# A change to a kernel

A Trainium2 kernel in raw Bass. Each change is traced through the code before it is run; then its result is given, and at the end why.

## The inputs

From the reference program:

~~~python
kernel_name = 'mk_decoder_postln_d2_seqx_r8_577a51'
~~~

The reference program's inputs, by name, type and shape:

~~~text
x: float32 [8, 256, 128]
ctx_1024: float32 [8, 512, 128]
L0_attn_ln_att_g: float32 [128]
L0_attn_ln_att_b: float32 [128]
L0_attn_ln_ffn_g: float32 [128]
L0_attn_ln_ffn_b: float32 [128]
L0_attn_att_time_decay: float32 [128]
L0_attn_att_time_first: float32 [128]
L0_attn_att_mix_k: float32 [128]
L0_attn_att_mix_v: float32 [128]
L0_attn_att_mix_r: float32 [128]
L0_attn_att_wk: float32 [128, 128]
L0_attn_att_wv: float32 [128, 128]
L0_attn_att_wr: float32 [128, 128]
L0_attn_att_wo: float32 [128, 128]
L0_attn_ffn_mix_k: float32 [128]
L0_attn_ffn_mix_r: float32 [128]
L0_attn_ffn_wk: float32 [128, 512]
L0_attn_ffn_wv: float32 [512, 128]
L0_attn_ffn_wr: float32 [128, 128]
L0_xattn_q_w: float32 [128, 128]
L0_xattn_k_w: float32 [128, 128]
L0_xattn_norm_w: float32 [128]
L0_xattn_gate_w: float32 [128, 128]
L0_xattn_gate_b: float32 [128]
L0_ffn_Wr: float32 [8, 128]
L0_ffn_W1: float32 [8, 128, 512]
L0_ffn_b1: float32 [8, 512]
L0_ffn_Wo: float32 [512, 128]
L0_ffn_bo: float32 [128]
L0_ffn_gamma: float32 [128]
L0_ffn_beta: float32 [128]
L1_attn_W_attn: float32 [128, 384]
L1_attn_b_attn: float32 [384]
L1_attn_W_proj: float32 [128, 128]
L1_attn_b_proj: float32 [128]
L1_xattn_Wq: float32 [1024, 128]
L1_xattn_bq: float32 [1024]
L1_xattn_Wk: float32 [1024, 128]
L1_xattn_bk: float32 [1024]
L1_xattn_Wv: float32 [1024, 128]
L1_xattn_bv: float32 [1024]
L1_xattn_Wo: float32 [128, 1024]
L1_ffn_Wr: float32 [128, 8]
L1_ffn_br: float32 [8]
L1_ffn_W1: float32 [8, 128, 512]
L1_ffn_b1: float32 [8, 512]
L1_ffn_W2: float32 [8, 512, 128]
L1_ffn_b2: float32 [8, 128]
~~~

## The kernel

This version passes the check below. Parts that the changes do not touch are left out, as marked.

~~~python
from contextlib import ExitStack
import concourse.bass as bass
from concourse import mybir
F32 = mybir.dt.float32
BF16 = mybir.dt.bfloat16
U32 = mybir.dt.uint32
ALU = mybir.AluOpType
ACT = mybir.ActivationFunctionType
AX = mybir.AxisListType
P = 128
D = 128
BATCH, SEQ, CTX = 8, 256, 512
GROUP = 2
ITERS = BATCH // GROUP
TOK = GROUP * SEQ
TT = TOK // P
QT = SEQ // P
# ... lines 18 to 28 left out
XH, DK = 16, 64
PAIRS = XH // 2
# ... lines 31 to 60 left out
):
    with ExitStack() as stack:
        def sb(name, shape, dt=F32):
            return stack.enter_context(nc.sbuf_tensor(name, shape, dt))
        def semaphore(name):
            return stack.enter_context(nc.semaphore(name))
# ... lines 67 to 81 left out
        xwT = sb("xwT", [P, 4, PAIRS, D])
# ... lines 83 to 99 left out
        before = sb("before", [P, P], BF16)
# ... lines 101 to 139 left out
        X1 = sb("X1", [P, TT, D])
# ... lines 141 to 167 left out
        cross_inv = sb("cross_inv", [P, 2, 8])
# ... lines 169 to 194 left out
        VQ = (X1[:, :, :], Y[:, :, :], O[:, :, :], OT[:, :].rearrange("p (t d) -> p t d", t=TT))
        cprob, cprobT = cross_c(4, CTX), cross_c(4, CTX)
        QTs = cross_c(2, TOK)
        CTs = cross_c(2, TOK)
# ... lines 199 to 241 left out
        ps = stack.enter_context(nc.psum_tensor("ps", [P, 8, 512], F32))
# ... lines 243 to 246 left out
        def seqs(i):
# ... lines 248 to 271 left out
        att_ps = semaphore("att_ps")
        kf_ps, kf_relu, kf_ready = semaphore("kf_ps"), semaphore("kf_relu"), semaphore("kf_ready")
        rf_ps, rf_ready, ffn_ps = semaphore("rf_ps"), semaphore("rf_ready"), semaphore("ffn_ps")
        LAYERS = 5
        layer_done, out_ready = semaphore("layer_done"), semaphore("out_ready")
        xT_ps, xT_ready = semaphore("xT_ps"), semaphore("xT_ready")
        ctxT_ps, ctxT_ready = semaphore("ctxT_ps"), semaphore("ctxT_ready")
        ssq_ready, rms_ready, nhat_ready = semaphore("ssq_ready"), semaphore("rms_ready"), semaphore("nhat_ready")
        xw_ready = semaphore("xw_ready")
        ntok_ready, nT_ps, nT_ready = semaphore("ntok_ready"), semaphore("nT_ps"), semaphore("nT_ready")
        gate_ps, gate_sum, alpha_ready = semaphore("gate_ps"), semaphore("gate_sum"), semaphore("alpha_ready")
        qp_ps, qp_ready = semaphore("qp_ps"), semaphore("qp_ready")
        lg_ps, lg_max, lg_exp = semaphore("lg_ps"), semaphore("lg_max"), semaphore("lg_exp")
        pT_ps, pT_ready, av_ps = semaphore("pT_ps"), semaphore("pT_ready"), semaphore("av_ps")
        route_ps, onehot_ready = semaphore("route_ps"), semaphore("onehot_ready")
        ohT_ps, ohT_ready = semaphore("ohT_ps"), semaphore("ohT_ready")
        pick_ps, xe_ready = semaphore("pick_ps"), semaphore("xe_ready")
        pre_ps, inter_ready, moe_ps = semaphore("pre_ps"), semaphore("inter_ready"), semaphore("moe_ps")
        qkv_ps, qk_ready, v_ready = semaphore("qkv_ps"), semaphore("qk_ready"), semaphore("v_ready")
        km_first, km_ready = semaphore("km_first"), semaphore("km_ready")
        far_keys_ready, far_ps, far_ready = (semaphore(n) for n in ("far_keys_ready", "far_ps", "far_ready"))
        s_ps, s_arg, s_exp = (semaphore(n) for n in ("s_ps", "s_arg", "s_exp"))
        sT_ps, sT_ready = semaphore("sT_ps"), semaphore("sT_ready")
        xg_ready, g_arg, g_exp = (semaphore(n) for n in ("xg_ready", "g_arg", "g_exp"))
        gT_ps, gT_ready = semaphore("gT_ps"), semaphore("gT_ready")
        vq_ready, so_ps, base_ready = semaphore("vq_ready"), semaphore("so_ps"), semaphore("base_ready")
        oT_ready, proj_ps = semaphore("oT_ready"), semaphore("proj_ps")
        NS = 2 * TT
        q_ps, k_ps, vx_ps = semaphore("q_ps"), semaphore("k_ps"), semaphore("vx_ps")
        q_ready, k_ready = semaphore("q_ready"), semaphore("k_ready")
        vx_ready = semaphore("vx_ready")
        c_ps, c_max, c_exp = (semaphore(n) for n in ("c_ps", "c_max", "c_exp"))
        cT_ps, cT_even, cT_odd = semaphore("cT_ps"), semaphore("cT_even"), semaphore("cT_odd")
        o_ps, context_ready = semaphore("o_ps"), semaphore("context_ready")
        wo_ps, wo_added = semaphore("wo_ps"), semaphore("wo_added")
        r1_ps, e1_arg, e1_exp = semaphore("r1_ps"), semaphore("e1_arg"), semaphore("e1_exp")
        two_hot, pos_ps, disp_ready = semaphore("two_hot"), semaphore("pos_ps"), semaphore("disp_ready")
        comb_ready, combT_ps, combT_ready = semaphore("comb_ready"), semaphore("combT_ps"), semaphore("combT_ready")
        xb_ps, xb_ready = semaphore("xb_ps"), semaphore("xb_ready")
        hid_ps, hid_ready = semaphore("hid_ps"), semaphore("hid_ready")
        y_ps, y_ready = semaphore("y_ps"), semaphore("y_ready")
        ysl_ps, ysl_ready, comb_ps = semaphore("ysl_ps"), semaphore("ysl_ready"), semaphore("comb_ps")
        def one_row(v):
            return v.rearrange("(a n) -> a n", a=1)
        def half(w, n):
            return w.rearrange("(t p) n -> p t n", p=P)
        loads = [
            (qw[:, :], q_w), (kw[:, :], k_w), (gw_raw[:, :], gate_w), (wr0_raw[:, :], m0_wr),
            (xw_raw[:, 0, :, :], half(x1_wq, D)), (xw_raw[:, 1, :, :], half(x1_wk, D)),
            (xw_raw[:, 2, :, :], half(x1_wv, D)),
            (xw_raw[:, 3, :, :], x1_wo.rearrange("p (j f) -> p j f", f=P)),
        ]
        layer_loads = [
            (w1a[:, :, :], m0_w1.rearrange("e c h -> c e h")), (wo0[:, :, :], half(m0_wo, D)),
            (wattn[:, :], a1_w), (wproj[:, :], a1_wp), (wr1[:, :], m1_wr),
            (w1b[:, :, :], m1_w1.rearrange("e c h -> c e h")),
        ] + [(w2b[:, e, :, :], half(m1_w2[e, :, :], D)) for e in range(E)]
        first_rows = []
        for row, v in ((R_LNG, ln_att_g), (R_LNB, ln_att_b), (R_FLNG, ln_ffn_g), (R_FLNB, ln_ffn_b),
                       (R_DECAY, time_decay), (R_FIRST, time_first), (R_MK, mix_k), (R_MV, mix_v),
                       (R_MR, mix_r), (R_FMK, ffn_mix_k), (R_FMR, ffn_mix_r), (R_NORMW, norm_w)):
            first_rows.append((col_rows[row:row + 1, :], one_row(v)))
        N_FIRST = len(first_rows)
        mix_loads = [(wk[:, :], att_wk), (wv[:, :], att_wv), (wr[:, :], att_wr)]
        rec_loads = [
            (col_rows[R_BATT:R_BATT + 2, :], a1_b[0:2 * D].rearrange("(j p) -> j p", p=P)),
            (col_rows[R_BQ:R_BQ + PAIRS, :], x1_bq.rearrange("(j p) -> j p", p=P)),
            (col_rows[R_BK:R_BK + PAIRS, :], x1_bk.rearrange("(j p) -> j p", p=P)),
            (col_rows[R_B1:R_B1 + E * HT, :], m1_b1.rearrange("e (h p) -> (e h) p", p=P)),
# ... lines 341 to 350 left out
        for w in range(4):
            for g in range(0, PAIRS, 4):
                weight_turns.append(([xw_raw[:, w, g + i, :] for i in range(4)], xwT[:, w, g:g + 4, :]))
# ... lines 354 to 380 left out
            for dst, src in mix_loads:
                sp.dma_start(dst, src).then_inc(mix_loaded, 16)
            for dst, src in rec_loads:
                sp.dma_start(dst, src).then_inc(rec_loaded, 16)
            for dst, src in loads:
                sp.dma_start(dst, src).then_inc(weights_loaded, 16)
            load_ctx(0)
            sp.dma_start(b1_rest, m0_b1).then_inc(b1_loaded, 16)
            for dst, src in layer_loads:
                sp.dma_start(dst, src).then_inc(layers_loaded, 16)
            sp.wait_ge(b1_split, 1)
            sp.dma_start(b1_parts[E:2 * E, :], b1_mid[:, :]).then_inc(b1_placed, 16)
            sp.dma_start(b1_parts[2 * E:3 * E, :], b1_low[:, :]).then_inc(b1_placed, 16)
            with sp.Fori(0, ITERS - 1) as it:
                sp.wait_ge(o_ps, it * (PAIRS * GROUP) + GROUP)
                load_x(it + 1)
                sp.wait_ge(o_ps, it * (PAIRS * GROUP) + 4 * GROUP)
                load_ctx(it + 1)
                store(it)
            store(ITERS - 1)
            sp.wait_ge(out_stored, 16 * ITERS + 1)
        @block.tensor
        def _(pe):
            def keep_awake(b, count):
                for _ in range(count):
                    pe.transpose(ps[:, b, 2 * P:3 * P], ident[:, :], ident[:, :])
            def turn_seq(src, b, seq):
                for t in range(seq * QT, (seq + 1) * QT):
                    last = pe.transpose(ps[:, b, t * P:(t + 1) * P], src[:, t, :], ident[:, :])
                return last
            def turn(src, b):
# ... lines 412 to 421 stand in the diff
                pe.wait_ge(xT_ready, (it * LAYERS + n - 1) * GROUP + seq + 1)
            def token_major(b, lhs, w):
                for t in range(TT):
                    last = pe.matmul(ps[:, b, t * D:(t + 1) * D], lhs[:, t * P:(t + 1) * P], w, start=True, stop=True)
                return last
            def token_major_seq(b, lhs, w, seq):
                for t in range(seq * QT, (seq + 1) * QT):
                    last = pe.matmul(ps[:, b, t * D:(t + 1) * D], lhs[:, t * P:(t + 1) * P], w, start=True, stop=True)
                return last
            def set_up(n):
                if n >= SETUP_BANKS:
                    pe.wait_ge(wT_sb, n - SETUP_BANKS + 1)
                b, i = n % SETUP_BANKS, n - N_TURNS
                if n < N_TURNS:
                    for g, src in enumerate(weight_turns[n][0]):
                        k = src.shape[0]
                        last = pe.transpose(ps[:, b, g * P:g * P + k], src, ident[0:k, 0:k])
                elif i == 0:
                    last = pe.matmul(ps[:, b, 0:D], qw[:, :], kw[:, :], start=True, stop=True)
                elif n == N_SETUP - 1:
                    pe.wait_ge(cols_ready, 4)
                    for j in range(PAIRS):
                        last = pe.matmul(ps[:, b, 0:D], xbv_wide[:, j, :], xwT[:, 3, j, :], start=(j == 0),
                                         stop=(j == PAIRS - 1))
                else:
                    row = broadcast_rows[i - 1][0]
                    last = pe.matmul(ps[:, b, 0:row.shape[1]], ones[0:1, :], row, start=True, stop=True)
                last.then_inc(wT_ps, 1)
            pe.wait_ge(ident_ready, 1)
            keep_awake(5, 20)
            pe.wait_ge(rows_loaded, 16 * len(first_rows))
# ... lines 453 to 464 left out
            def rec_project(n, i, b):
                z, w = ((zk, wk), (zv, wv), (zr, wr))[i]
                if i == 0:
                    pe.wait_ge(mix_ready, n * 3 + 1)
                else:
                    pe.wait_ge(vr_mix_ready, n * 2 + i)
                pe.matmul(bank(b), w[:, :], z[:, :, :], start=True, stop=True).then_inc(kvr_ps, 1)
# ... lines 472 to 510 left out
            def first_recurrent(n):
# ... lines 512 to 519 left out
                keep_awake(5, 26)
# ... lines 521 to 523 left out
                keep_awake(5, 14)
# ... lines 525 to 533 left out
                keep_awake(3, 8)
# ... lines 535 to 541 left out
            def memory(it):
                for seq in range(GROUP):
                    project_k(6, 1 + seq, seq)
                turn_x(it, 1)
# ... lines 546 to 550 left out
                keep_awake(1, 5)
# ... lines 552 to 614 left out
            def mixture_top1(it):
                turn_x(it, 2)
# ... lines 617 to 677 left out
            def project_q(it, j, b):
                pe.matmul(bank(b), xwT[:, 0, j, :], XT[:, :], start=True, stop=True).then_inc(q_ps, 1)
            def project_k(j, b, seq):
                pe.matmul(bank(b), xwT[:, 1, j, :], ctxT[:, seq * CTX:(seq + 1) * CTX], start=True, stop=True)\
                    .then_inc(k_ps, 1)
            def project_v(j, b, seq):
                for k in range(KT):
                    c = seq * KT + k
                    last = pe.matmul(ps[:, b, k * P:(k + 1) * P], ctxT[:, c * P:(c + 1) * P], xwT[:, 2, j, :],
# ... lines 687 to 692 left out
            def sparse_attention(it):
                turn_x(it, 3)
# ... lines 695 to 722 left out
                def scores(u):
# ... lines 724 to 729 left out
                    for s in (2 * (u % 2), 2 * (u % 2) + 1):
                        r = slice(s * SW, (s + 1) * SW)
# ... lines 732 to 734 left out
                def turn_probs(u):
# ... lines 736 to 740 left out
                    for i in range(2 * QUAD):
                        for w in range(2):
                            r = slice(w * DK, (w + 1) * DK)
                            last = pe.transpose(ps[:, 4 + w, i * DK:(i + 1) * DK], SP_[u % 2][r, i, :], ident[r, r])
# ... lines 745 to 755 left out
                def values(n, parts=(0, P)):
# ... lines 757 to 764 left out
                    for c in parts:
                        for i in range(QUAD):
                            for s in range(STRIPS):
                                r = slice(s * SW, (s + 1) * SW)
# ... lines 769 to 790 left out
                keep_awake(5, 5)
# ... lines 792 to 818 left out
            def cross_attention(it, more_groups=True):
                turn_x(it, 4)
                def scores(j, t):
                    if t == 0:
                        pe.wait_ge(q_ready, it * PAIRS + j + 1)
                    for h in range(2):
                        r = slice(h * DK, (h + 1) * DK)
                        pe.matmul(bank(2 * (t % 2) + h), QTs[r, j % 2, t * P:(t + 1) * P], keys_of(j, t // QT)[r, :],
                                  start=True, stop=True).then_inc(c_ps, 1)
                def turn_probs(j, t):
                    for h in range(2):
                        pe.wait_ge(c_exp, it * (NS * PAIRS) + j * NS + 2 * t + h + 1)
                        if h == 0:
                            if t == 0 and j >= 2:
                                pe.wait_ge(wo_added, it * (PAIRS - 1) + j - 1)
                            if t or j:
                                pe.wait_ge(cT_even, it * (TT * PAIRS) + j * TT + t)
                                pe.wait_ge(cT_odd, it * (TT * PAIRS) + j * TT + t)
                            else:
                                keys_read(it, 3, 1)
                        for k in range(KT):
                            for u in range(2):
                                r = slice(u * DK, (u + 1) * DK)
                                o = (h * KT + k) * DK
                                last = pe.transpose(ps[:, 4 + u, o:o + DK], cprob[r, 2 * (t % 2) + h, k * P:(k + 1) * P],
                                                    ident[r, r])
                        last.then_inc(cT_ps, 1)
                def turned_read(j, n):
                    for copied in (cT_even, cT_odd):
                        pe.wait_ge(copied, it * (TT * PAIRS) + j * TT + n)
                def values(j, seq):
                    if seq:
                        pe.wait_ge(context_ready, it * (PAIRS * GROUP) + j * GROUP + 1)
                    elif j:
                        pe.wait_ge(context_ready, it * (PAIRS * GROUP) + j * GROUP)
                    turned_read(j, (seq + 1) * QT)
                    for k in range(KT):
                        for h in range(2):
                            r = slice(h * DK, (h + 1) * DK)
                            o = (h * KT + k) * DK
                            last = pe.matmul(ps[r, 6, seq * SEQ:(seq + 1) * SEQ], values_of(j, seq)[:, k, r],
                                             cprobT[:, :, o:o + DK], start=(k == 0), stop=(k == KT - 1))
                    last.then_inc(o_ps, 1)
                def project_out(j, seqs, b):
                    pe.wait_ge(context_ready, it * (PAIRS * GROUP) + j * GROUP + seqs[-1] + 1)
                    for t in range(seqs[0] * QT, (seqs[-1] + 1) * QT):
                        for h in range(2):
                            r = slice(h * DK, (h + 1) * DK)
# ... lines 867 to 877 stand in the diff
                    if t == 1 and j == 0:
                        queries_read(0)
                        project_q(it, 1, 7)
                    if t == 2 and j == 2 and more_groups:
                        queries_read(3)
                        rec_turn(it + 1, 1, 7)
                    if t == 2 and j in (3, 4) and more_groups:
                        queries_read(j + 1)
                        rec_project(it + 1, j - 3, 7)
                    if t == 3 and 0 < j < PAIRS - 1:
                        turned_read(j, TT)
                        project_out(j - 1, range(GROUP), 4)
                    if t == 3 and j + 2 < PAIRS:
                        queries_read(j + 1)
                        if j == 2 and more_groups:
                            pe.wait_ge(hT_ready, (it + 1) * 2 + 1)
# ... lines 894 to 902 stand in the diff
                    r = slice(seq * SEQ, (seq + 1) * SEQ)
                    last = pe.matmul(ps[:, 7, r], xwT[:, 0, 0, :], XT[:, r], start=True, stop=True)
                last.then_inc(q_ps, 1)
                project_v(3, 6, 1)
                keys_read(it, 0, 1)
                scores(0, 0)
                values_read(it, 3, 1)
                scores(0, 1)
                for j in range(PAIRS):
                    for t in range(TT):
                        turn_probs(j, t)
                        beside_turns(j, t)
                        if t + 2 < TT:
                            scores(j, t + 2)
                        elif j + 1 < PAIRS:
                            scores(j + 1, t + 2 - TT)
                        beside_scores(j, t)
# ... lines 920 to 928 stand in the diff
                        turned_x_read(it, 5, t // QT)
                    last = pe.matmul(ps[:, 1, t * E:(t + 1) * E], XT[:, t * P:(t + 1) * P], wr1[:, :],
                                     start=True, stop=True)
                last.then_inc(r1_ps, 1)
                if more:
                    turn_ctx(it + 1, 5)
                    keep_awake(4, 4)
                    for seq in range(GROUP):
                        pe.wait_ge(ctxT_ready, (it + 1) * 2 + seq + 1)
                        project_k(5, 3 + seq, seq)
                else:
                    keep_awake(6, 32)
                pe.wait_ge(two_hot, it + 1)
                for t in range(TT):
                    o = ps[:, 2, t * E:(t + 1) * E]
                    if t % QT:
                        pe.matmul(o, ones_bf[:, :], A_bf[:, t - 1, :], start=True, stop=False)
                    last = pe.matmul(o, before[:, :], A_bf[:, t, :], start=(t % QT == 0), stop=True)
                last.then_inc(pos_ps, 1)
                if more:
                    for seq in range(GROUP):
                        project_v(5, seq, seq)
                    keys_read(it + 1, 5, 1)
                else:
                    keep_awake(6, 18)
                pe.wait_ge(disp_ready, it + 1)
                for b in range(GROUP):
                    for tq in range(QT):
                        t = b * QT + tq
                        last = pe.matmul(ps[:, 3 + b, 0:SLOTS], X[:, t, :], disp[:, t, :], start=(tq == 0),
                                         stop=(tq == QT - 1))
# ... lines 960 to 1008 left out
                else:
                    keep_awake(0, 3)
# ... lines 1011 to 1039 left out
        def _(act):
# ... lines 1041 to 1057 left out
            def x_turned(it, n):
                for seq in range(GROUP):
                    act.wait_ge(xT_ps, (it * LAYERS + n - 1) * GROUP + seq + 1)
                    r = slice(seq * SEQ, (seq + 1) * SEQ)
# ... lines 1062 to 1066 left out
            def rec_turned(n, k, b, scale, shift):
                act.wait_ge(hT_ps, n * 2 + k)
                act.activation(hT[:, :, 1:SEQ + 1], seqs(b), ACT.Identity, bias=col(shift), scale=col(scale))\
                    .then_inc(hT_ready, 1)
            def rec_projected(n, i, b):
                act.wait_ge(kvr_ps, n * 3 + i + 1)
                copy((kS, vS)[i][:, :, :], seqs(b)).then_inc(kvr_ready, 1)
# ... lines 1074 to 1080 left out
            def rec_receptance(n, b):
                act.wait_ge(kvr_ps, n * 3 + 3)
                act.activation(rS[:, :, :], seqs(b), ACT.Sigmoid).then_inc(kvr_ready, 1)
# ... lines 1084 to 1239 left out
            def cross_attention(it, more_groups=True):
                def queries(j):
                    act.wait_ge(q_ps, it * PAIRS + j + 1)
                    act.activation(QTs[:, j % 2, :], bank(7), ACT.Identity, bias=bq_scaled[:, j:j + 1],
                                   scale=float(DK) ** -0.5).then_inc(q_ready, 1)
# ... lines 1245 to 1249 left out
                def keep_context(j, seq):
                    act.wait_ge(o_ps, it * (PAIRS * GROUP) + j * GROUP + seq + 1)
                    r = slice(seq * SEQ, (seq + 1) * SEQ)
                    copy(CTs[:, j % 2, r], ps[:, 6, r]).then_inc(context_ready, 1)
                def pair(j):
                    for t in range(TT):
# ... lines 1256 to 1272 left out
                        if t == 2 and j == 2 and more_groups:
                            rec_turned(it + 1, 1, 7, R_LNG, R_LNB)
                        if t == 2 and j in (3, 4) and more_groups:
                            rec_projected(it + 1, j - 3, 7)
                        if t in (1, 2) and j in (5, 6) and more_groups:
# ... lines 1278 to 1351 left out
        def _(pool):
# ... lines 1353 to 1386 left out
            def head_constants():
                strips = head_mask[:, :].rearrange("p (s i) -> p s i", i=QUAD)
                pool.tensor_tensor(quad_mask[:, :], strips[:, 0, :], strips[:, 1, :], ALU.add)
# ... lines 1390 to 1393 left out
                for s in range(2, STRIPS):
                    pool.drain()
                    pool.tensor_tensor(quad_mask[:, :], quad_mask[:, :], strips[:, s, :], ALU.add)
                pool.drain()
            def inverse_root(values, result, seq):
                r = slice(seq * QT, (seq + 1) * QT)
# ... lines 1400 to 1413 left out
            def rec_value_mix():
                for z, r in ((zv, R_MV), (zr, R_MR)):
                    pool.tensor_tensor(z[:, :, :], dT[:, :, :], col(r).unsqueeze(2).to_broadcast([P, GROUP, SEQ]), ALU.mult)
                    pool.drain()
                    pool.tensor_tensor(z[:, :, :], z[:, :, :], hT[:, :, 0:SEQ], ALU.add).then_inc(vr_mix_ready, 1)
# ... lines 1419 to 1430 left out
            def rec_weighted_values(n):
                pool.wait_ge(wkv_exp, n * 4 + 2)
                pool.tensor_tensor(b2v[:, :, :], ex[1][:, :, :], vS[:, :, :], ALU.mult).then_inc(b2v_ready, 1)
            def rec_own_values(n):
                pool.wait_ge(wkv_exp, n * 4 + 4)
                pool.tensor_tensor(bv_[:, :, :], ex[3][:, :, :], vS[:, :, :], ALU.mult)
            def rec_numerator(n):
                pool.wait_ge(p_ready, n + 1)
                pool.tensor_tensor(t_num[:, :, :], ex[2][:, :, :], p_num[:, :, 0:SEQ], ALU.mult)
                pool.drain()
                pool.tensor_tensor(t_num[:, :, :], t_num[:, :, :], bv_[:, :, :], ALU.add)
            def rec_numerator_gated(n):
                pool.drain()
                pool.wait_ge(kvr_ready, n * 3 + 3)
                pool.tensor_tensor(t_num[:, :, :], t_num[:, :, :], rS[:, :, :], ALU.mult).then_inc(tnum_ready, 1)
# ... lines 1446 to 1456 left out
            def group(it, more=True, beside_memory=None):
                for seq in range(GROUP):
                    pool.wait_ge(ssq_ready, it * GROUP + seq + 1)
                    r = slice(seq * QT, (seq + 1) * QT)
                    pool.tensor_tensor(ssq_eps[:, r], ssq[:, r], eps_rms[:, r], ALU.add)
# ... lines 1462 to 1464 left out
                for t in range(TT):
                    last = pool.tensor_tensor(nTok[:, t, :], NHAT[:, t, :], normw_bc[:, :], ALU.mult)
# ... lines 1467 to 1472 left out
                def keys_of_tile(n):
                    t = SP_ORDER[n]
                    pool.tensor_tensor(km[n % 2].rearrange("p (i k) -> p i k", i=QUAD),
                                       kT[:, t * P:(t + 1) * P].unsqueeze(1).to_broadcast([P, QUAD, P]),
                                       quad_mask[:, :].unsqueeze(2).to_broadcast([P, QUAD, P]), ALU.mult)\
                        .then_inc(km_ready, 1)
                pool.wait_ge(km_first, it + 1)
                for b in range(GROUP):
                    k0 = b * SEQ + P - CB
                    last = pool.tensor_tensor(far_keys[:, b, :].rearrange("p (h c) -> p h c", c=CB),
                                              kT[:, k0:k0 + CB].unsqueeze(1).to_broadcast([P, NH, CB]),
                                              head_mask[:, :].unsqueeze(2).to_broadcast([P, NH, CB]), ALU.mult)
# ... lines 1485 to 1488 left out
                for i in range(QUAD):
                    last = pool.tensor_tensor(VQ[i].rearrange(by_head, h=NH), V[:, :, :].rearrange(by_head, h=NH),
                                              quad_heads[:, i:i + 1, :].unsqueeze(3).to_broadcast([P, TT, NH, HD]),
                                              ALU.mult)
# ... lines 1493 to 1495 left out
                pool.tensor_tensor(NHAT[:, :, :], X[:, :, :], bproj_bc[:, :].unsqueeze(1).to_broadcast([P, TT, D]),
                                   ALU.add).then_inc(base_ready, 1)
# ... lines 1498 to 1531 left out
        def _(dve):
            def tiles_of(seq):
                return range(seq * QT, (seq + 1) * QT)
            def half_of(view, seq):
                return view[:, seq * QT:(seq + 1) * QT, :]
            def moments(src, seq):
                for t in tiles_of(seq):
                    dve.bn_stats(bn[:, t, 0:6], src[:, t, :])
                dve.drain()
                for t in tiles_of(seq):
                    last = dve.bn_aggr(mv[:, t, :], bn[:, t, :])
                return last
            def normalised(src, dst, seq):
                for t in tiles_of(seq):
                    last = dve.tensor_scalar(dst[:, t, :], src[:, t, :], mv[:, t, 0:1], rstd[:, t:t + 1],
                                             ALU.subtract, ALU.mult)
# ... lines 1548 to 1564 left out
            def token_shift(z, r, done):
                for b in range(GROUP):
                    last = dve.scalar_tensor_tensor(out=z[:, b, :], in0=dT[:, b, :], scalar=col(r),
                                                    in1=hT[:, b, 0:SEQ], op0=ALU.mult, op1=ALU.add)
# ... lines 1569 to 1585 left out
            def rec_running_max(n):
                dve.wait_ge(kvr_ready, n * 3 + 1)
                for b in range(GROUP):
                    last = dve.tensor_tensor_scan(o_max[:, b, 1:SEQ + 1], w_bc[:, :], kS[:, b, :], -1e38, ALU.add, ALU.max)
                last.then_inc(o_max_ready, 1)
            def rec_first_max():
                for b in range(GROUP):
                    last = dve.scalar_tensor_tensor(out=o_new[:, b, :], in0=kS[:, b, :], scalar=col(R_FIRST),
                                                    in1=o_max[:, b, 0:SEQ], op0=ALU.add, op1=ALU.max)
                last.then_inc(o_new_ready, 1)
            def rec_key_sum(n):
                dve.wait_ge(wkv_exp, n * 4 + 2)
                for b in range(GROUP):
                    dve.tensor_tensor_scan(q_den[:, b, 1:SEQ + 1], ex[0][:, b, :], ex[1][:, b, :], 0.0, ALU.mult, ALU.add)
            def rec_value_sum(n):
                dve.wait_ge(b2v_ready, n + 1)
                for b in range(GROUP):
                    last = dve.tensor_tensor_scan(p_num[:, b, 1:SEQ + 1], ex[0][:, b, :], b2v[:, b, :], 0.0,
                                                  ALU.mult, ALU.add)
                last.then_inc(p_ready, 1)
            def rec_denominator(n):
                dve.drain()
                dve.wait_ge(wkv_exp, n * 4 + 4)
                dve.tensor_tensor(t_den[:, :, :], ex[2][:, :, :], q_den[:, :, 0:SEQ], ALU.mult)
                dve.drain()
                dve.tensor_tensor(t_den[:, :, :], t_den[:, :, :], ex[3][:, :, :], ALU.add)
# ... lines 1612 to 1614 left out
            def rec_wkv(n):
                dve.drain()
                dve.wait_ge(tnum_ready, n + 1)
                dve.tensor_tensor(rec[:, :, :], rec[:, :, :], t_num[:, :, :], ALU.mult).then_inc(wkv_ready, 1)
            def rec_second_norm(n):
                dve.wait_ge(att_ps, n + 1)
                for seq in range(GROUP):
                    dve.tensor_tensor(half_of(X1, seq), half_of(X0, seq), half_of(tiles(4), seq), ALU.add)
                    dve.drain()
                    moments(X1, seq).then_inc(rvar_ready, 1)
                rec_normalised(n, 2, X1, NHAT, xhat_ready)
# ... lines 1626 to 1630 left out
            def rec_feed(n, last_use_of_x=None):
                for h in range(HT):
                    dve.wait_ge(kf_relu, n * HT + h + 1)
                    dve.tensor_tensor(big2[:, h, :], big[:, h, :], big[:, h, :], ALU.mult).then_inc(kf_ready, 1)
                dve.tensor_tensor(X1[:, :, :], X1[:, :, :], X0[:, :, :], ALU.add)
                dve.wait_ge(rf_ready, n + 1)
                for seq in range(GROUP):
                    dve.wait_ge(ffn_ps, n * GROUP + seq + 1)
                    h = half_of(rf, seq)
                    dve.tensor_tensor(h, h, half_of(tiles(5 + seq), seq), ALU.mult)
                    dve.drain()
                    dve.tensor_tensor(h, h, half_of(X1, seq), ALU.add)
# ... lines 1643 to 1645 left out
            def mixed_weights(w, row, done):
                dve.tensor_scalar(own_w[w], (wk, wv, wr)[w][:, :], col(row), None, ALU.mult)
# ... lines 1648 to 1651 left out
            def first_max(b):
                return dve.tensor_tensor_scan(o_max[:, b, 1:SEQ + 1], w_bc[:, :], kS[:, b, :], -1e38, ALU.add, ALU.max)
            def first_columns():
# ... lines 1655 to 1657 left out
                dve.tensor_scalar(decay_w[:, :], decay_e[:, :], -1.0, None, ALU.mult).then_inc(cols_ready, 1)
                mixed_weights(1, R_MV, vr_mix_ready)
                dve.tensor_scalar(w_bc[:, :], w_bc[:, :], decay_w[:, 0:1], None, ALU.add).then_inc(cols_ready, 1)
                mixed_weights(2, R_MR, vr_mix_ready)
            def other_columns():
                dve.wait_ge(wT_sb, 2)
                dve.tensor_scalar(bq_scaled[:, :], cols[:, R_BQ:R_BQ + PAIRS], float(DK) ** -0.5, None, ALU.mult)\
                    .then_inc(cols_ready, 1)
                dve.tensor_scalar(battq_scaled[:, :], col(R_BATT), float(HD) ** -0.5, None, ALU.mult)\
                    .then_inc(cols_ready, 1)
            def first_recurrent(n):
# ... lines 1669 to 1681 left out
                dve.tensor_tensor(b2v[:, :, :], ex[1][:, :, :], vS[:, :, :], ALU.mult).then_inc(b2v_ready, 1)
                rec_value_sum(n)
                dve.wait_ge(wkv_exp, 4)
                dve.tensor_tensor(bv_[:, :, :], ex[3][:, :, :], vS[:, :, :], ALU.mult)
# ... lines 1686 to 1694 left out
            def memory(it):
                for seq in range(GROUP):
                    dve.wait_ge(rms_ready, it * GROUP + seq + 1)
                    for t in tiles_of(seq):
                        last = dve.tensor_scalar(NHAT[:, t, :], X[:, t, :], rms_inv[:, t:t + 1], None, ALU.mult)
                    last.then_inc(nhat_ready, 1)
                dve.tensor_scalar(lg_scale[:, :], rms_inv[:, :], float(D) ** -0.5, None, ALU.mult)
                for t in range(TT):
# ... lines 1703 to 1706 left out
                    dve.tensor_tensor(nmax[:, t:t + 1], lg_nmax[:, t:t + 1], lg_scale[:, t:t + 1], ALU.mult)\
                        .then_inc(lg_max, 1)
                    if t == 1:
                        dve.wait_ge(gate_ps, it + 1)
                        dve.tensor_tensor(alpha[:, :, :], tiles(7), gate_bc[:, :].unsqueeze(1).to_broadcast([P, TT, D]),
                                          ALU.add).then_inc(gate_sum, 1)
# ... lines 1713 to 1716 left out
                def gated(seq):
                    y = half_of(Y, seq)
                    dve.wait_ge(av_ps, it * GROUP + seq + 1)
                    for t in tiles_of(seq):
                        dve.scalar_tensor_tensor(out=Y[:, t, :], in0=ps[:, 6 + seq, t * D:(t + 1) * D],
                                                 scalar=rinv[:, t:t + 1], in1=X[:, t, :], op0=ALU.mult,
# ... lines 1723 to 1725 left out
                    dve.tensor_tensor(y, y, half_of(alpha, seq), ALU.mult)
                    dve.drain()
                    dve.scalar_tensor_tensor(out=y, in0=half_of(X, seq), scalar=2.0, in1=y, op0=ALU.mult, op1=ALU.add)
                    dve.drain()
                layer_norm(it, 1, gated, Y, X, layer_done)
            def mixture_top1(it):
# ... lines 1732 to 1746 left out
                for e in range(E):
                    dve.wait_ge(pick_ps, it * E + e + 1)
                    dve.tensor_tensor(XE[:, e % 2, :], XT[:, :], bank(3 + e % 2), ALU.mult).then_inc(xe_ready, 1)
                for t in range(TT):
                    dve.tensor_tensor(NHAT[:, t, :], X[:, t, :], bo_bc[:, :], ALU.add)
                    dve.tensor_tensor(X1[:, t, :], X[:, t, :], beta_bc[:, :], ALU.add)
                dve.memset(bn_eps, 1e-12 * D)
                dve.drain()
                for seq in range(GROUP):
                    dve.wait_ge(moe_ps, it * GROUP + seq + 1)
                    dve.tensor_tensor(half_of(Y, seq), half_of(NHAT, seq), half_of(tiles(1 + seq), seq), ALU.add)
# ... lines 1758 to 1760 left out
                    for t in tiles_of(seq):
                        dve.scalar_tensor_tensor(out=Y[:, t, :], in0=Y[:, t, :], scalar=mv[:, t, 0:1],
                                                 in1=gamma_bc[:, :], op0=ALU.subtract, op1=ALU.mult)
                dve.memset(bn_eps, 1e-5 * D)
                dve.drain()
                def post_normalised(seq):
                    dve.wait_ge(rstd_ready, it * (LNS * GROUP) + GROUP + seq + 1)
                    for t in tiles_of(seq):
                        dve.scalar_tensor_tensor(out=Y[:, t, :], in0=Y[:, t, :], scalar=rstd[:, t:t + 1],
                                                 in1=X1[:, t, :], op0=ALU.mult, op1=ALU.add)
                    dve.drain()
                layer_norm(it, 3, post_normalised, Y, X, layer_done)
            def sparse_attention(it):
                def unit(u):
# ... lines 1775 to 1786 left out
                    dve.tensor_tensor(SP_[u % 2], scored, nm.unsqueeze(2).to_broadcast([P, 2 * QUAD, P]), ALU.add)\
                        .then_inc(s_arg, 1)
                def far(n):
                    b = SP_ORDER[n] // QT
                    by_key = "p (h c) -> p h c"
                    dve.tensor_tensor(G[:, b, :].rearrange(by_key, c=CB), far_scores[:, b, :].rearrange(by_key, c=CB),
                                      s_nmax[:, n, :].unsqueeze(2).to_broadcast([P, NH, CB]), ALU.add).then_inc(g_arg, 1)
                def divided(n):
                    t, o = SP_ORDER[n], 6 + n % 2
                    r = slice(t * P, (t + 1) * P)
# ... lines 1797 to 1799 left out
                    dve.tensor_tensor(qT[:, r], ps[:, o, 0:P], kT[:, r], ALU.mult).then_inc(oT_ready, 1)
                def add_attention(seq):
                    dve.wait_ge(proj_ps, it * GROUP + seq + 1)
                    dve.tensor_tensor(half_of(Y, seq), half_of(NHAT, seq), half_of(tiles(1 + seq), seq), ALU.add)
# ... lines 1804 to 1815 left out
                for i in range(QUAD):
                    last = dve.tensor_scalar(km[0][:, i * P:(i + 1) * P], kT[:, t * P:(t + 1) * P], quad_mask[:, i:i + 1],
                                             None, ALU.mult)
                last.then_inc(km_first, 1)
                dve.wait_ge(qkv_ps, it * 4 + 4)
                dve.tensor_tensor(V[:, :, :], tiles(7), bv_bc[:, :].unsqueeze(1).to_broadcast([P, TT, D]), ALU.add)
                dve.tensor_tensor(Vgb.rearrange("p b h d -> p b (h d)"),
                                  ps[:, 6, 0:GROUP * D].rearrange("p (b d) -> p b d", b=GROUP),
                                  bv_bc[:, :].unsqueeze(1).to_broadcast([P, GROUP, D]), ALU.add).then_inc(v_ready, 1)
                for u in range(UNITS):
                    unit(u)
                    if u == 0:
                        dve.tensor_tensor(Vg.rearrange("p b (h d) -> p b h d", h=NH), Vgb,
                                          head_mask[:, :].unsqueeze(2).unsqueeze(1).to_broadcast([P, GROUP, NH, HD]),
                                          ALU.mult)
                        dve.wait_ge(far_ready, it + 1)
                        dve.tensor_reduce(far_nmax[:, :, :], far_scores.rearrange("p b (h c) -> p b h c", c=CB), AX.X,
                                          ALU.max, negate=True)
                    if u % 2 and SP_ORDER[u // 2] % QT == 1:
                        far(u // 2)
                for n in range(3):
                    divided(n)
                dve.wait_ge(base_ready, it + 1)
                add_attention(0)
                divided(3)
                attended(0)
                add_attention(1)
                attended(1)
            def cross_attention(it, more_groups=True):
                def row_max(j, s):
                    dve.wait_ge(c_ps, it * (NS * PAIRS) + j * NS + s + 1)
                    dve.tensor_reduce(nmax[:, s:s + 1], bank(s % 4), AX.X, ALU.max, negate=True)\
                        .then_inc(c_max, 1)
                def turned(j, t):
                    dve.wait_ge(cT_ps, it * (NS * PAIRS) + j * NS + 2 * t + 2)
                    dve.tensor_copy(cprobT[:, 2 * (t % 2), :], bank(4)).then_inc(cT_even, 1)
                def add_products(j, h, tiles_, b):
                    for t in tiles_:
                        last = dve.scalar_tensor_tensor(out=X1[:, t, :], in0=ps[:, b, t * D:(t + 1) * D],
# ... lines 1855 to 1862 stand in the diff
                def row_max_ahead(j, t, h):
                    if t + 2 < TT:
                        row_max(j, 2 * (t + 2) + h)
                    elif j + 1 < PAIRS:
                        row_max(j + 1, 2 * (t + 2 - TT) + h)
                def beside_values(j):
                    if not more_groups:
                        return
                    if j == 1:
                        rec_first_moments(it + 1)
                    if j == 2:
                        rec_first_normalised(it + 1)
                    if j == 3:
                        rec_key_mix(it + 1)
                    if j == 4:
                        rec_running_max(it + 1)
                    if j == 5:
                        rec_first_max()
                    if j == 6:
                        rec_key_sum(it + 1)
# ... lines 1883 to 1889 stand in the diff
                    for h in range(2):
                        row_max_ahead(j, 1, h)
# ... lines 1892 to 1903 stand in the diff
                dve.drain()
                dve.tensor_tensor(X1[:, :, :], X[:, :, :], xbv_out[:, :].unsqueeze(1).to_broadcast([P, TT, D]), ALU.add)
                for s in range(4):
                    row_max(0, s)
# ... lines 1908 to 1921 stand in the diff
                if more:
                    rec_denominator(it + 1)
                dve.wait_ge(r1_ps, it + 1)
                dve.tensor_tensor(lg[:, :, :], ps[:, 1, 0:TT * E].rearrange("p (t e) -> p t e", t=TT),
                                  br_bc[:, :].unsqueeze(1).to_broadcast([P, TT, E]), ALU.add)
                dve.drain()
                for t in range(TT):
                    dve.max(top[:, t, :], lg[:, t, :])
                dve.drain()
                dve.tensor_tensor(ex1[:, :, :], lg[:, :, :], top[:, :, 0:1].to_broadcast([P, TT, E]), ALU.subtract)\
                    .then_inc(e1_arg, 1)
                for t in range(TT):
                    dve.max_index(topi[:, t, :], top[:, t, :], lg[:, t, :])
                dve.drain()
                dve.tensor_copy(topf[:, :, :], topi[:, :, 0:2])
                dve.drain()
                for t in range(TT):
                    dve.tensor_scalar(A[:, t, :], iota_e[:, 0:E], topf[:, t, 0:1], None, ALU.is_equal)
                    dve.tensor_scalar(onehot[:, t, 0:E], iota_e[:, 0:E], topf[:, t, 1:2], None, ALU.is_equal)
                dve.drain()
                dve.tensor_tensor(A[:, :, :], A[:, :, :], onehot[:, :, 0:E], ALU.add)
                dve.drain()
                dve.tensor_copy(A_bf[:, :, :], A[:, :, :]).then_inc(two_hot, 1)
                dve.wait_ge(e1_exp, it + 1)
                dve.tensor_reduce(esum[:, :], ex1[:, :, :], AX.X, ALU.add)
                dve.drain()
                dve.reciprocal(einv[:, :], esum[:, :])
                dve.drain()
                dve.tensor_tensor(ex1[:, :, :], ex1[:, :, :], einv[:, :].unsqueeze(2).to_broadcast([P, TT, E]), ALU.mult)
                dve.wait_ge(pos_ps, it + 1)
                dve.scalar_tensor_tensor(out=posA[:, :, :], in0=ps[:, 2, 0:TT * E].rearrange("p (t e) -> p t e", t=TT),
                                         scalar=1.0, in1=A[:, :, :], op0=ALU.add, op1=ALU.mult)
# ... lines 1954 to 1963 left out
                def combined():
                    for t in range(TT):
                        last = dve.tensor_tensor(slots(comb, t), slots(disp, t), per_expert(ex1, t), ALU.mult)
                    last.then_inc(comb_ready, 1)
                def add_mixture(seq):
                    dve.wait_ge(comb_ps, it * GROUP + seq + 1)
                    dve.tensor_tensor(half_of(Y, seq), half_of(X, seq), half_of(tiles(4 - seq), seq), ALU.add)
# ... lines 1971 to 2025 left out
~~~

## The check

Each version is built for the chip and then run in the instruction-level simulator with its race detector on. The run must end, and the outputs must be finite and agree with the reference within bounds. A version can fail by a data race, a semaphore race, a deadlock, NaN or inf, wrong values, a read of memory that it has not written, or a refusal by the build. The simulator fills memory that was never written with NaN and refuses most reads of bytes that still belong to an earlier tile. The race detector takes semaphore waits and drains, with what follows from them, as order. Queue order serves between TensorE's matmuls and transposes, except in the row-tile case below; on another engine it does not order a compute instruction's write after an earlier compute instruction's read, whatever the distance. It also counts as data races, when nothing orders them, two engines on one PSUM bank and 32-partition quadrant, reads included; two matmuls from different row tiles of one tiling mode into one bank and quadrant; and two Pool instructions in which different Q7 cores both read or both write the same 16 partitions, the cores being counted from each operand's start partition. A wait on an engine's compute instruction covers its earlier compute instructions. Most reads of SBUF or PSUM bytes last written under another tensor's name are refused, padding included.

## Change 1, to the kernel above

~~~diff
--- before.py
+++ after.py
@@ -412,10 +412,8 @@
                 for seq in range(GROUP):
                     last = turn_seq(src, b, seq)
                 return last
-            def turn_x(it, n, between=0):
-                for seq in range(GROUP):
-                    if seq:
-                        keep_awake(6, between)
+            def turn_x(it, n, seqs=range(GROUP)):
+                for seq in seqs:
                     pe.wait_ge(layer_done, it * (LAYERS * GROUP) + (n - 1) * GROUP + seq + 1)
                     turn_seq(X, XT_BANKS[n - 1][seq], seq).then_inc(xT_ps, 1)
             def turned_x_read(it, n, seq=GROUP - 1):
@@ -867,11 +865,20 @@
                             last = pe.matmul(ps[:, b + h, t * D:(t + 1) * D], CTs[r, j % 2, t * P:(t + 1) * P],
                                              xwT[r, 3, j, :], start=True, stop=True)
                     last.then_inc(wo_ps, 1)
+                def project_out_half(j, seq, b):
+                    pe.wait_ge(context_ready, it * (PAIRS * GROUP) + j * GROUP + seq + 1)
+                    for t in range(seq * QT, (seq + 1) * QT):
+                        for h in range(2):
+                            r = slice(h * DK, (h + 1) * DK)
+                            o = (h * QT + t % QT) * D
+                            last = pe.matmul(ps[:, b, o:o + D], CTs[r, j % 2, t * P:(t + 1) * P],
+                                             xwT[r, 3, j, :], start=True, stop=True)
+                    last.then_inc(wo_ps, 1)
                 def queries_read(j):
                     pe.wait_ge(q_ready, it * PAIRS + j + 1)
                 def beside_turns(j, t):
                     if t == 2 and j == PAIRS - 1:
-                        project_out(j - 1, range(GROUP), 0)
+                        project_out_half(j - 1, 1, 0)
                     if t == 3 and j == PAIRS - 1:
                         project_out(j, [0], 2)
                 def beside_scores(j, t):
@@ -894,9 +901,9 @@
                         if j in (3, 4) and more_groups:
                             pe.wait_ge(kvr_ready, (it + 1) * 3 + j - 2)
                         project_q(it, j + 2, 7)
-                    if t == 3 and j == 6 and more_groups:
-                        queries_read(7)
-                        rec_project(it + 1, 2, 7)
+                    if t == 3 and j == PAIRS - 2:
+                        queries_read(PAIRS - 1)
+                        project_out_half(j, 0, 7)
                 values_read(it, 2, 0)
                 for seq in range(GROUP):
                     turned_x_read(it, 4, seq)
@@ -920,9 +927,13 @@
                         if t % QT == QT - 1:
                             values(j, t // QT)
                 project_out(PAIRS - 1, [1], 4)
-                keep_awake(6, 34)
+                turn_x(it, 5, [0])
+                if more_groups:
+                    pe.wait_ge(wo_added, (it + 1) * (PAIRS - 1))
+                    rec_project(it + 1, 2, 7)
+                keep_awake(6, 14 if more_groups else 22)
             def mixture_top2(it, more=True):
-                turn_x(it, 5, between=4)
+                turn_x(it, 5, [1])
                 keep_awake(6, 3)
                 for t in range(TT):
                     if t % QT == 0:
@@ -1855,8 +1866,17 @@
                                                         scalar=cross_inv[:, j % 2, 2 * t + h:2 * t + h + 1], in1=X1[:, t, :],
                                                         op0=ALU.mult, op1=ALU.add)
                     return last
+                def add_half(j, seq, h, b):
+                    if h == 0:
+                        dve.wait_ge(wo_ps, it * (PAIRS + 2) + j + seq + 1)
+                    for t in tiles_of(seq):
+                        o = (h * QT + t % QT) * D
+                        last = dve.scalar_tensor_tensor(out=X1[:, t, :], in0=ps[:, b, o:o + D],
+                                                        scalar=cross_inv[:, j % 2, 2 * t + h:2 * t + h + 1], in1=X1[:, t, :],
+                                                        op0=ALU.mult, op1=ALU.add)
+                    return last
                 def add_pair(j, b):
-                    dve.wait_ge(wo_ps, it * (PAIRS + 1) + j + 1)
+                    dve.wait_ge(wo_ps, it * (PAIRS + 2) + j + 1)
                     add_products(j, 0, range(TT), b)
                     dve.drain()
                     add_products(j, 1, range(TT), b + 1).then_inc(wo_added, 1)
@@ -1883,7 +1903,12 @@
                     if j == 7:
                         rec_value_sum(it + 1)
                 def pair(j):
+                    last_pair = j == PAIRS - 1
+                    if last_pair:
+                        add_half(j - 1, 0, 0, 7)
                     turned(j, 0)
+                    if last_pair:
+                        add_half(j - 1, 0, 1, 7)
                     row_max_ahead(j, 0, 0)
                     turned(j, 1)
                     row_max_ahead(j, 0, 1)
@@ -1892,12 +1917,16 @@
                     beside_values(j)
                     turned(j, 2)
                     row_max_ahead(j, 2, 0)
+                    if last_pair:
+                        add_half(j - 1, 1, 0, 0)
                     turned(j, 3)
                     row_max_ahead(j, 2, 1)
                     for h in range(2):
                         row_max_ahead(j, 3, h)
-                    if j:
-                        add_pair(j - 1, 4 if j < PAIRS - 1 else 0)
+                    if last_pair:
+                        add_half(j - 1, 1, 1, 0).then_inc(wo_added, 1)
+                    elif j:
+                        add_pair(j - 1, 4)
                     dve.wait_ge(c_exp, it * (NS * PAIRS) + (j + 1) * NS)
                     dve.reciprocal(cross_inv[:, j % 2, :], rsum[:, j % 2, :])
                     dve.drain()
@@ -1908,14 +1937,13 @@
                 for j in range(PAIRS):
                     pair(j)
                 def add_last(seq):
-                    dve.wait_ge(wo_ps, it * (PAIRS + 1) + PAIRS + seq)
+                    dve.wait_ge(wo_ps, it * (PAIRS + 2) + PAIRS + 1 + seq)
                     for h in range(2):
                         add_products(PAIRS - 1, h, tiles_of(seq), 2 + 2 * seq + h)
                         dve.drain()
                 for seq in range(GROUP):
                     add_last(seq)
                     moments(X1, seq).then_inc(var_ready, 1)
-                for seq in range(GROUP):
                     dve.wait_ge(rstd_ready, it * (LNS * GROUP) + 4 * GROUP + seq + 1)
                     normalised(X1, X, seq).then_inc(layer_done, 1)
             def mixture_top2(it, more=True):
~~~

### Trace

1. The diff, hunk by hunk:
   - `turn_x` takes a `seqs` argument; the `between` keep-awake into bank 6 goes.
   - `project_out_half(j, seq, b)` is new on TensorE. It writes four 128-column blocks of one bank `b` and increments `wo_ps` once. `beside_turns(7, 2)` calls it for pair 6, sequence 1, bank 0.
   - `beside_scores(6, 3)` loses `rec_project(it + 1, 2, 7)` and gains `project_out_half(6, 0, 7)`.
   - After the last pair come `turn_x(it, 5, [0])`, a `wo_added` wait, `rec_project(it + 1, 2, 7)` and a shorter keep-awake. `mixture_top2` then turns sequence 1 only.
   - On VectorE, `add_half` is new, the `wo_ps` stride goes from PAIRS + 1 to PAIRS + 2, and `pair(7)` adds pair 6 in four pieces.
   - `add_last` waits for later `wo_ps` values, and its loop now also normalises each sequence before the next is added.

2. `wo_ps` counts. `project_out(j - 1, ...)` runs for j = 1..6, giving 6 increments. The halves of pair 6 give 7 and 8, and the two `project_out` calls of pair 7 give 9 and 10. That is PAIRS + 2 = 10 per trip. `add_half(6, 0)` waits for it*10 + 7 and `add_half(6, 1)` for it*10 + 8. `add_last` waits for it*10 + 9 and it*10 + 10. `add_pair(j)` for j = 0..5 waits for it*10 + 1 to it*10 + 6. All of these match, in trip 0 and in later ones.

3. `wo_added` counts. `add_pair` gives 6 and the last `add_half(6, 1, 1, 0).then_inc(wo_added, 1)` gives the seventh: PAIRS - 1 = 7 per trip. `pe.wait_ge(wo_added, (it + 1) * (PAIRS - 1))` asks for 7 in trip 0 and 14 in trip 1. `turn_probs(7, 0)` asks for it*7 + 6, which `add_pair(5)` in `pair(6)` supplies. No count is short.

4. Can the new order of waits form a cycle? `project_out_half(6, 0, 7)` waits for `context_ready` at it*16 + 13, which follows `values(6, 0)`, issued at t = 1 of pair 6. `project_out_half(6, 1, 0)` waits for it*16 + 14, which follows `values(6, 1)`, issued at t = 3 of pair 6. Both producers precede their waiters in TensorE's queue. `turn_x(it, 5, [0])` needs the first `layer_done` of this layer, which needs `wo_ps` 9; that increment is issued at pair 7, t = 3. In the printed queues no cycle appears. The ScalarE and Pool lines that take up `kvr_ps` for the moved `rec_project` and that raise `rstd_ready` are left out, so their placement cannot be judged.

5. Are banks 7 and 0 free for the halves? Bank 7: `queries_read(PAIRS - 1)` waits until ScalarE has read the last queries out of `bank(7)`. Bank 0 at (7, 2): its last tenant is `scores(7, 2)` with h = 0. `turn_probs(7, 2)` has waited for `c_exp` at it*64 + 7*8 + 5, and with h = 1 for + 6, so the exponentials of those scores are complete; their use of the maxima follows `row_max`. The later `rec_project` into bank 7 waits for the seventh `wo_added`, after VectorE's reads of that bank. Against other engines both banks are covered by these waits.

6. Are the matmuls inside `project_out_half` safe against each other? The deciding lines are `r = slice(h * DK, (h + 1) * DK)`, `o = (h * QT + t % QT) * D` and `pe.matmul(ps[:, b, o:o + D], CTs[r, j % 2, ...], xwT[r, 3, j, :], ...)`. With DK = 64 and QT = 2, sequence 0 runs:
   - t = 0, h = 0: rows 0-63, bank 7 columns 0-127.
   - t = 0, h = 1: rows 64-127, bank 7 columns 256-383.
   - t = 1, h = 0: rows 0-63, columns 128-255.
   - t = 1, h = 1: rows 64-127, columns 384-511.

   The contraction is 64 rows deep and starts at partition 0 or 64, so h = 0 and h = 1 are two row tiles of the same tiling mode. Each output spans all 128 partitions, so every quadrant of the bank is written by both.

7. Does anything separate them? Nothing stands between the four matmuls: no wait, and only the last one increments. The columns are disjoint, but the Trainium skill's PSUM page says that different row tiles may not access one PSUM bank at the same time, that software must synchronise them, and that disjoint columns of one bank still collide. It measured two such TensorE writes raising a collision or giving silently wrong sums. The check likewise withholds queue order across row tiles. The older `project_out` writes `ps[:, b + h, ...]`, one bank per row tile, and `scores` uses `bank(2 * (t % 2) + h)`. `turn_probs` uses bank `4 + u`. The new helper collapses this separation into one bank, so the suspicion stands. It recurs in bank 0 for sequence 1.

8. VectorE's accumulation into `X1` across `add_half(6, 0, 0, 7)` and `add_half(6, 0, 1, 7)`: the second reads what the first wrote, with only `turned(7, 0)` between them and no drain. The `cT_ps` wait inside `turned` comes from TensorE and does not follow the first add. The skill's VectorE page measured that one intervening VectorE operation removes stale reads. Whether the detector accepts that spacing is not settled by the printed lines, so this is a secondary doubt of the same class. The pair for sequence 1 has the same shape around `turned(7, 3)`, since the `row_max_ahead` calls there do nothing for j = 7.

9. Operands: `cross_inv[:, 0, ...]` for pair 6 is written by the reciprocal in `pair(6)` and drained before `pair(7)`. Each `add_half` has one PSUM tensor and one SBUF tensor, which is legal. The output blocks fit 512 columns, and each matmul starts and stops its own columns, so no accumulation is lost. The banks in `XT_BANKS[4]` are left out and decide nothing here.

10. Weighing: the semaphore counts close. The conflict of step 6 occurs in trip 0 on every schedule, at pair 6, t = 3, before the doubt of step 8 or anything later. The forecast is a reported data race between matmuls of two row tiles in bank 7.

Verdict before the run: it fails with a data race (chance of passing: 4 in 100).

### Result

The version failed with a data race.

~~~text
PsumBankConflict: PSUM bank conflict (core 0): PE WRITE(ps) and the earlier PE WRITE(ps) both use PSUM bank 7, partitions 0-31, and nothing orders them: the earlier instruction is PE instruction #1393 and engine PE is only synchronized with PE instructions through #1382. PSUM collision: two Tensor Engine matmuls from different row tiles (stationary operands at SBUF partitions 0 and 64, tiling mode 64x128) write the same PSUM bank quadrant (partitions 0-127 and 0-127) without ordering. The PE array runs different row tiles of one tiling mode concurrently; on trn2 this is NRT error 1004 (PSUM_COLLISION) at 4 or more fp32 columns per matmul and silently wrong sums at 1-2 columns.
Prior Instruction I-1888 :  PE Matmult wait:S[context_ready]>=13 out=[dt.float32@ps_set+3584:[[4096, 128], [1, 128]]] in=[dt.float32@xwT_set+3840:[[4096, 64], [1, 128]], dt.float32@arena_set+5120:[[10240, 64], [1, 128]]] start_tensor_calc=True stop_tensor_calc=True tile_size=(64, 128) tile_position=(0, 0) 
Current Instruction I-1889 :  PE Matmult out=[dt.float32@ps_set+3840:[[4096, 128], [1, 128]]] in=[dt.float32@xwT_set+265984:[[4096, 64], [1, 128]], dt.float32@arena_set+660480:[[10240, 64], [1, 128]]] start_tensor_calc=True stop_tensor_calc=True tile_size=(64, 128) tile_position=(64, 0) 
~~~

## Trying a fix

Steps 6 and 7 found it: PE instruction #1393, waiting for `context_ready` 13, is `t = 0, h = 0` of `project_out_half(6, 0, 7)`, and I-1889 is its `h = 1`. A completed wait must separate the row tiles; step 8's undrained `X1` additions are ordered too.

~~~diff
--- before.py
+++ after.py
@@ -305,4 +305,5 @@
         o_ps, context_ready = semaphore("o_ps"), semaphore("context_ready")
         wo_ps, wo_added = semaphore("wo_ps"), semaphore("wo_added")
+        wo_rows = semaphore("wo_rows")
         r1_ps, e1_arg, e1_exp = semaphore("r1_ps"), semaphore("e1_arg"), semaphore("e1_exp")
         two_hot, pos_ps, disp_ready = semaphore("two_hot"), semaphore("pos_ps"), semaphore("disp_ready")
@@ -868,7 +869,10 @@
                 def project_out_half(j, seq, b):
                     pe.wait_ge(context_ready, it * (PAIRS * GROUP) + j * GROUP + seq + 1)
-                    for t in range(seq * QT, (seq + 1) * QT):
-                        for h in range(2):
-                            r = slice(h * DK, (h + 1) * DK)
+                    for h in range(2):
+                        r = slice(h * DK, (h + 1) * DK)
+                        if h:
+                            last.then_inc(wo_rows, 1)
+                            pe.wait_ge(wo_rows, it * GROUP + seq + 1)
+                        for t in range(seq * QT, (seq + 1) * QT):
                             o = (h * QT + t % QT) * D
                             last = pe.matmul(ps[:, b, o:o + D], CTs[r, j % 2, t * P:(t + 1) * P],
@@ -1870,4 +1874,6 @@
                     if h == 0:
                         dve.wait_ge(wo_ps, it * (PAIRS + 2) + j + seq + 1)
+                    else:
+                        dve.drain()
                     for t in tiles_of(seq):
                         o = (h * QT + t % QT) * D
~~~

Both `h = 0` matmuls now complete before either `h = 1` matmul, in banks 7 and 0 alike. `wo_rows` rises twice per trip, to `it * GROUP + 1` and `it * GROUP + 2`, exactly as waited for, and `wo_ps` keeps its counts. The drain orders both updates of `X1`. The main remaining risk is a deadlock around the moved `rec_project`, since its ScalarE and Pool consumers are not printed. Chance of passing: 80 in 100.

The patched version passed the check.

The pass confirms that a completed wait between the row tiles ends the collision, and that the deadlock feared around the moved `rec_project` did not occur in the simulator; the version was not run on a chip. The patch cures the fault and keeps each half in one bank, giving up the overlap of the two row tiles. The `dve.drain()` was not tested alone, so its need is not proven.

## Why change 1 failed

The deciding rule is on the Trainium skill's PSUM page, in the check and in the message: two row tiles of one tiling mode may not write one bank and quadrant unordered, even at disjoint columns. Before the change, `ps[:, b + h, ...]` gave each row tile its own bank. A chip would be harmed too: that page measured error 1004 at 4 or more fp32 columns, and these matmuls write 128.

The trace in hindsight. The forecast was right, and by the right cause: steps 6 and 7 give the very pair reported. The counts recheck: `wo_ps` 10 per trip, `wo_added` 7, `context_ready` 13 and 14.

The failing run settled only the bank 7 pair; it did not reach the same shape in bank 0. The patched version orders both, since both go through `project_out_half`.

Step 8's doubt, the undrained second add into `X1`, was never run to a verdict, because the patched version drains before both second adds. The deadlock that step 4 could not rule out did not occur in the patched version's run. Step 4 and the text of the fix go too far on one point. The consumers of the moved `rec_project` are printed as definitions: `rec_receptance` on ScalarE waits for `kvr_ps` at `n * 3 + 3`, and `rec_numerator_gated` on Pool waits for `kvr_ready` at `n * 3 + 3`, not for `kvr_ps`. Their calls, the line that raises `rstd_ready` and `XT_BANKS` are not printed, so the absence of a deadlock rests on the run.

To carry over. When matmuls of one tiling mode whose SBUF operands start in different row tiles (here at partitions 0 and 64) write one PSUM bank and quadrant, look for a completion wait or an explicit drain between the row tiles, or give each row tile its own bank; disjoint columns and TensorE queue order do not separate them.
